# A change to a kernel

A Trainium2 kernel in raw Bass. Each change is traced through the code before it is run; then its result is given, and at the end why.

## The inputs

From the reference program:

~~~python
kernel_name = 'mk_adaln_d1_jaxref_r8_8630c1'
_drawn_inputs = setup_inputs
def setup_inputs(seed: int=0):
    np.random.seed(seed)
    _w = jnp.asarray
    def _L0_attn_setup():
        import jax, jax.numpy as jnp
        import numpy as np
        H = 256
        NH = 16
        HD = H // NH
        WINDOW = 128
        EPS = 1e-06
        ROPE_THETA = 10000.0
        def _rms_norm(x, w):
            var = jnp.mean(x * x, axis=-1, keepdims=True)
            return x * jax.lax.rsqrt(var + EPS) * w
        def _rope(x, offset=0):
            S = x.shape[-2]
            pos = jnp.arange(offset, offset + S, dtype=jnp.float32)
            inv_freq = 1.0 / ROPE_THETA ** (jnp.arange(0, HD, 2, dtype=jnp.float32) / HD)
            freqs = pos[:, None] * inv_freq[None, :]
            cos = jnp.cos(freqs)[None, None]
            sin = jnp.sin(freqs)[None, None]
            x1, x2 = jnp.split(x, 2, axis=-1)
            return jnp.concatenate([x1 * cos - x2 * sin, x2 * cos + x1 * sin], axis=-1)
        key = jax.random.key(seed)
        k1, k2, k3 = jax.random.split(key, 3)
        B, S = (2, 256)
        return {'hidden_states': jax.random.normal(k1, (B, S, H), dtype=jnp.float32), 'w_qkv': jax.random.normal(k2, (3 * H, H), dtype=jnp.float32) * (1.0 / np.sqrt(H)), 'q_norm_w': jnp.ones((H,), dtype=jnp.float32), 'k_norm_w': jnp.ones((H,), dtype=jnp.float32), 'w_o': jax.random.normal(k3, (H, H), dtype=jnp.float32) * (1.0 / np.sqrt(H))}
    _L0_attn_in = _L0_attn_setup()
    def _L0_ffn_setup():
        import jax, jax.numpy as jnp
        import numpy as np
        TOP_K = 2
        key = jax.random.key(seed)
        ks = jax.random.split(key, 5)
        B, T, D, E, H = (4, 256, 256, 8, 176)
        s = 1.0 / np.sqrt(D)
        sh = 1.0 / np.sqrt(H)
        return {'x': jax.random.normal(ks[0], (B, T, D), dtype=jnp.float32), 'Wg': jax.random.normal(ks[1], (E, D), dtype=jnp.float32) * s, 'W1': jax.random.normal(ks[2], (E, H, D), dtype=jnp.float32) * s, 'W2': jax.random.normal(ks[3], (E, H, D), dtype=jnp.float32) * s, 'W3': jax.random.normal(ks[4], (E, D, H), dtype=jnp.float32) * sh}
    _L0_ffn_in = _L0_ffn_setup()
    _L0_c = _w((lambda *s: np.random.randn(*s).astype(np.float32) * 0.05)(8, 256))
    _L0_wmod = _w((lambda *s: np.random.randn(*s).astype(np.float32) * 0.05)(256, 6 * 256) * 256 ** (-0.5))
    _d = {'L0_attn_hidden_states': _L0_attn_in['hidden_states'], 'L0_attn_w_qkv': _L0_attn_in['w_qkv'], 'L0_attn_q_norm_w': _L0_attn_in['q_norm_w'], 'L0_attn_k_norm_w': _L0_attn_in['k_norm_w'], 'L0_attn_w_o': _L0_attn_in['w_o'], 'L0_ffn_Wg': _L0_ffn_in['Wg'], 'L0_ffn_W1': _L0_ffn_in['W1'], 'L0_ffn_W2': _L0_ffn_in['W2'], 'L0_ffn_W3': _L0_ffn_in['W3'], 'L0_c': _L0_c, 'L0_wmod': _L0_wmod}
    _x0 = _d['L0_attn_hidden_states']
    _d['L0_attn_hidden_states'] = jax.random.normal(jax.random.fold_in(jax.random.key(seed), 1), (8, 512, 256), dtype=_x0.dtype)
    del _x0
    return _d
def setup_inputs(seed=0):
    import zlib
    import numpy as np
    out = dict(_drawn_inputs(seed))
    spreads = {'L0_attn_q_norm_w': (1.0, 0.6), 'L0_attn_k_norm_w': (1.0, 0.6)}
    factors = {}
    for name, (base, spread) in spreads.items():
        noise = np.random.default_rng([zlib.crc32(name.encode()), seed]).standard_normal(out[name].shape)
        drawn = base * np.exp(spread * noise) if base else spread * noise
        out[name] = jnp.asarray(drawn.astype(out[name].dtype))
    for name, factor in factors.items():
        out[name] = (out[name] * factor).astype(out[name].dtype)
    return out
~~~

## The kernel

This version passes the check below. Parts that the changes do not touch are left out, as marked.

~~~python
from contextlib import ExitStack
import numpy as np
import concourse.bass as bass
from concourse import mybir
F32 = mybir.dt.float32
F32R = mybir.dt.float32r
BF16 = mybir.dt.bfloat16
F16 = mybir.dt.float16
ACT = mybir.ActivationFunctionType
ALU = mybir.AluOpType
AX_X = mybir.AxisListType.X
P = 128
B, S, D = 8, 512, 256
T = S // P
KD = D // P
NH, HD = 16, 16
WINDOW = 128
E, HID = 8, 176
FH = E * HID
NC = FH // P
HALVES = 2
HH = NH // HALVES
PAIRS = HH // 2
G = 2
UNITS = G * T
# ... lines 26 to 32 stand in the diff
LATE_STEPS = 1 + KD
ROUTE_STEPS = 11
WCOLS = 2 * FH * KD
W3COLS = NC * D
# ... lines 37 to 39 left out
NU = HALVES * UNITS
TURN_AT = {0: 2, 2: 3}
MAX_AT = {1: 1, 3: 2, 5: 3}
MAX_ROWS_AT = 6
# ... lines 44 to 53 stand in the diff
def ring_jobs():
    def queries(half, t):
# ... lines 56 to 67 stand in the diff
        if PV_LAG <= u < NU + PV_LAG:
            jobs += [("pv", u - PV_LAG)]
        if u in TURN_AT:
            jobs += turned(1, TURN_AT[u])
        if u in MAX_AT:
# ... lines 73 to 78 stand in the diff
            jobs += [("oT", u - OUT_AT)]
        if u == NU:
# ... lines 81 to 93 stand in the diff
    def before(self):
        return Row(self.base, self.shift - 1)
    def after(self):
        return Row(self.base, self.shift + 1)
    def index(self):
        return self.base + self.shift
    def exists(self):
        return not isinstance(self.base, int) or 0 <= self.base + self.shift < B
class Event:
    def __init__(self, sem, per_row, step=1, ahead=0):
        self.sem, self.per_row, self.step, self.ahead = sem, per_row, step, ahead
    def grant(self, eng):
        eng.sem_inc(self.sem, self.per_row * self.step)
    def at(self, row, k):
        more = ((row.shift + self.ahead) * self.per_row + k + 1) * self.step
        return row.base * (self.per_row * self.step) + more
def last_on(ring, slot, count):
    return max(n for n in range(count) if n % ring == slot)
def build(nc, x, w_qkv_t, q_norm, k_norm, w_o_t, w_g_t, w_ffn, c_t, w_mod, rope, gates, out):
    ctx = ExitStack()
    with ctx:
        def sb(name, shape, dt=F32):
            return ctx.enter_context(nc.sbuf_tensor(name, shape, dt))
        def before(name, shape):
            with nc.sbuf_tensor(name, shape, F32) as buffer:
                return buffer
# ... lines 120 to 123 left out
        def event(name, per_row, step=1, ahead=0):
            return Event(sem(name), per_row, step, ahead)
# ... lines 126 to 130 left out
        wg = sb("wg", [P, 2, KD, E], F32R)
        wg_raw = sb("wg_raw", [P, KD, E])
        ident = sb("ident", [P, P])
# ... lines 134 to 136 left out
        few_rows = sb("few_rows", [P, FH], F32R)
# ... lines 138 to 160 left out
        h2 = sb("h2", [P, 2, KD, S], F32R)
        h2_bf = sb("h2_bf", [P, KD, S], BF16)
        square = sb("square", [P, 2, D])
        logits_t = square.rearrange("p s c -> p (s c)")[0:E, :]
# ... lines 165 to 174 left out
        k_t = [sb("k_t", [P, PAIRS, S], F32R)[:, :, :], h1.rearrange("p s k c -> p (s k) c")]
# ... lines 176 to 186 left out
        logits = sb("logits", [P, T, E])
        top1 = sb("top1", [P, T])
        shifted = sb("shifted", [P, T, E])
        exps = sb("exps", [P, T, E])
        beats = sb("beats", [P, T, E, E])
        ties = sb("ties", [P, T, E, E])
        rank = sb("rank", [P, T, E])
        route_sum = sb("route_sum", [P, T])
# ... lines 195 to 203 stand in the diff
        raw_o = attn.rearrange("p t h d -> p (t h d)")[:, 0:KD * D].rearrange("p (k c) -> p k c", k=KD)
        raw_mod = [raw_mod0[:, :], probs.rearrange("p r h c -> p (r h c)")[:, 0:6 * D]]
        flat = xn.rearrange("p t c -> p (t c)")
        gate_rows = [gated_proj.rearrange("p t c -> p (t c)")[0:B, :], flat[0:B, 0:2 * D], flat[0:B, 2 * D:4 * D]]
        ring = [psum(f"ring{n}") for n in range(RING)]
        ps_a, ps_b = psum("ps_a"), psum("ps_b")
# ... lines 210 to 227 left out
        gb_loaded = event("gb_loaded", 1, 16)
        max_rows_set = event("max_rows_set", 4, 16)
        kept = event("kept", 1)
# ... lines 231 to 236 stand in the diff
        normed = [event(f"normed{n}", 1) for n in range(2)]
        modulated = [event(f"modulated{n}", KD) for n in range(2)]
        h_split = [event(f"h_split{n}", KD) for n in range(2)]
# ... lines 240 to 265 left out
        logits_t_out = event("logits_t_out", 1)
        logits_out = event("logits_out", 1)
        shifted_out = event("shifted_out", 1)
# ... lines 269 to 276 stand in the diff
        a_read = event("a_read", NC, ahead=1)
        b_read = event("b_read", NC, ahead=1)
        weighed = event("weighed", NC, ahead=1)
        g_hi_out = event("g_hi_out", NC)
        g_lo_out = event("g_lo_out", NC, ahead=1)
# ... lines 282 to 286 left out
        def p_lo_wait(eng, row, unit):
            half, n = divmod(unit, UNITS)
            if n in ON_POOL:
                eng.wait_ge(p_lo_pool.sem, p_lo_pool.at(row, half * len(ON_POOL) + ON_POOL.index(n)))
            else:
                on_dve = [m for m in range(UNITS) if m not in ON_POOL]
# ... lines 293 to 298 stand in the diff
                n -= RING
                if n < 0:
                    row, n = row.before(), last_on(RING, SLOT[job] % RING, len(JOBS))
# ... lines 302 to 310 stand in the diff
                eng.wait_ge(modulated[1].sem, modulated[1].at(row, at[0]))
            if kind == "qk":
                eng.wait_ge(qk_weighted.sem, qk_weighted.at(next_row, at[0]))
            if kind == "v":
                eng.wait_ge(v_sub.sem, v_sub.at(next_row, at[0]))
            if kind == "qT":
                eng.wait_ge(q_t_out.sem, q_t_out.at(row, at[0] * T + at[1]))
            if kind == "kT":
                eng.wait_ge(k_t_out.sem, k_t_out.at(row, at[0] * T + at[1]))
            if kind == "max":
                eng.wait_ge(maxed.sem, maxed.at(row, (at[0] * T + at[1]) * 2 * G + at[2]))
            if kind == "mT":
                eng.wait_ge(max_t_out.sem, max_t_out.at(row, at[0]))
            if kind == "st":
                eng.wait_ge(exped.sem, exped.at(row, at[0] * 2 + at[1]))
            if kind == "pv":
                eng.wait_ge(pv_read.sem, pv_read.at(row, at[0]))
            if kind == "oT":
                eng.wait_ge(attn_t_lo.sem, attn_t_lo.at(row, at[0]))
            if kind == "op":
                eng.wait_ge(proj_read.sem, proj_read.at(row, at[0]))
# ... lines 332 to 335 left out
        def y_before(eng, f, m):
            if m >= 2:
                eng.wait_ge(y_done.sem, y_done.at(f, m - 2))
            else:
                eng.wait_ge(y_done.sem, y_done.at(f.before(), last_on(2, m, NC)))
        def low_probs(eng, row, unit, done):
            nq = queries(unit)
            eng.wait_ge(p_hi_out.sem, p_hi_out.at(row, unit))
            eng.tensor_tensor(p_lo[:, unit % 3, :, 0:nq], probs[:, unit % 2, :, 0:nq], p_hi[:, unit % 3, :, 0:nq],
                              ALU.subtract).then_inc(done.sem, 1)
# ... lines 346 to 348 left out
        def run(place, point):
            for n in places_at(point):
                place(n)
        block = ctx.enter_context(nc.Block())
        @block.sync
        def _(sp):
# ... lines 355 to 372 left out
            def attention(row):
                if row.after().exists():
                    sp.wait_ge(normed[0].sem, normed[0].at(row, 0))
                    sp.nop(nofuse=True)
                    sp.dma_start(x_early[:, :, :], x[row.after().index()]).then_inc(x_early_loaded.sem, 16)
                if row.before().exists():
                    sp.wait_ge(kept.sem, kept.at(row.before(), 0))
# ... lines 380 to 388 left out
                if row.before().exists():
                    store(row.before())
                    sp.wait_ge(y_read.sem, y_read.at(row.before(), 1))
# ... lines 392 to 401 left out
        def _(pool):
# ... lines 403 to 441 left out
            def early_tile(row, t):
# ... lines 443 to 445 left out
                pool.tensor_tensor(
                    heads(by_sin[:, t % 2, :]), heads(weighted[:, t % 2, :]),
                    sin[:, t, :].unsqueeze(1).broadcast_to((P, 4 * NH, HD // 2)), ALU.mult).then_inc(sin_done.sem, 1)
                pool.wait_ge(v_mid.sem, v_mid.at(row, t))
                pool.tensor_tensor(v_parts[:, t, :, 2 * HD:3 * HD], v_rest[:, t % 2, :, :],
                                   v_parts[:, t, :, HD:2 * HD], ALU.subtract).then_inc(v_done.sem, 1)
# ... lines 452 to 460 left out
            def attention(row, place):
                next_row = row.after()
# ... lines 463 to 466 left out
                for u in range(END):
                    if u < NU and u % UNITS in ON_POOL:
                        low_probs(pool, row, u, p_lo_pool)
                    if u == STATS_AT and next_row.exists():
                        layer_norm(next_row, 0)
                    run(place, ("unit", u))
                    t = u - NU - 3
                    if 0 <= t < T and next_row.exists():
                        early_tile(next_row, t)
                    if u == OUT_AT + T + 1:
                        layer_norm(row, 1)
                for n in range(2):
                    run(place, ("end", n))
            def split_piece(place):
                n, odd = divmod(place, 2)
                if odd or n >= PIECES:
                    return
                pool.wait_ge(piece_hi, n + 1)
                a, z = n * PIECE, (n + 1) * PIECE
                low = w12_lo[:, a:z] if z <= WCOLS else w3_lo[:, a - WCOLS:z - WCOLS]
                pool.tensor_tensor(low, raw_ffn[:, n % 2, :], w_hi[:, a:z].bitcast(F32),
# ... lines 488 to 504 stand in the diff
            attention(Row(0), split_piece)
            g_lo_out.grant(pool)
            weighed.grant(pool)
# ... lines 508 to 510 left out
            for place in range(PLACES):
                experts(Row(B - 1), place)
        @block.scalar
        def _(act):
            act.wait_ge(mod_loaded, 16 * (1 + KD))
            act.activation(ct_tmp[:, :, :], ct[:, :, :], ACT.Exp, scale=-1.0).then_inc(silu_exp, 1)
# ... lines 517 to 522 left out
            def modulate(row, which):
                for k in range(KD):
                    job = ("ln", k) if which else ("early ln", k)
                    if which:
                        act.wait_ge(ring_full.sem, ring_full.at(row, JOB[job]))
                    else:
                        act.wait_ge(early_full.sem, early_full.at(row, EARLY_JOB[job]))
# ... lines 530 to 532 left out
                    act.activation(h_f32[:, :], bank(job)[:, :], ACT.Identity,
                                   scale=cmod[:, 2 * which, k, b], bias=cmod[:, 2 * which + 1, k, b])\
# ... lines 535 to 547 left out
            def v_middle(row, t):
                act.wait_ge(v_sub.sem, v_sub.at(row, t))
                act.activation(v_parts[:, t, :, HD:2 * HD], v_rest[:, t % 2, :, :], ACT.Copy).then_inc(v_mid.sem, 1)
            def max_out(row, half):
                act.wait_ge(ring_full.sem, ring_full.at(row, JOB[("mT", half)]))
                act.activation(neg_max_t, bank(("mT", half))[0:HH, :], ACT.Copy, scale=-1.0).then_inc(max_t_out.sem, 1)
            def attention(row, place, routing):
                next_row = row.after()
# ... lines 556 to 571 left out
                for u in range(END):
# ... lines 573 to 579 left out
                    run(place, ("unit", u))
                    if 0 <= u - OUT_AT < T:
                        t = u - OUT_AT
                        act.wait_ge(ring_full.sem, ring_full.at(row, JOB[("oT", t)]))
                        act.activation(attn_t[:, t % 2, 0, :, :],
                                       bank(("oT", t))[:, 0:D].rearrange("p (k c) -> p k c", k=KD), ACT.Copy)\
                            .then_inc(attn_t_hi.sem, 1)
                    if next_row.exists():
                        if u == NU:
                            modulate(next_row, 0)
                        if 0 <= u - NU - 3 < T:
                            early_tile(next_row, u - NU - 3)
                        if 0 <= u - NU - 4 < T:
                            v_middle(next_row, u - NU - 4)
                if next_row.exists():
                    v_middle(next_row, T - 1)
                run(place, ("end", 0))
                modulate(row, 1)
# ... lines 598 to 611 stand in the diff
                    act.wait_ge(qk_rstd_ready.sem, qk_rstd_ready.at(row, t // 2))
                act.wait_ge(rotated.sem, rotated.at(row, t))
                if half * T + t >= 2:
                    act.wait_ge(ring_full.sem, ring_full.at(row, JOB[("kT", *divmod(half * T + t - 2, T))]))
                for s, dst in ((0, q_parts[:, slot, :, 0:2 * HD].rearrange("p h (r d) -> p h r d", r=2)),
                               (1, k_parts[:, slot, :, :].rearrange("p h (r d) -> p h r d", d=HD)[:, :, 0:3:2, :])):
                    src = rot[:, 2 * s + half, t, :].rearrange("p (h d) -> p h d", d=HD)
                    ins = act.activation(dst, src.unsqueeze(2).broadcast_to((P, HH, 2, HD)), ACT.Copy,
                                         scale=qk_rstd[:, t, s:s + 1])
                ins.then_inc(qk_hi.sem, 1)
            def transposed_out(row, half, t):
                at = slice(t * P, (t + 1) * P)
                for job, dst, done in (("qT", q_t[half][:, :, at], q_t_out), ("kT", k_t[half][:, :, at], k_t_out)):
                    act.wait_ge(ring_full.sem, ring_full.at(row, JOB[(job, half, t)]))
                    act.activation(dst, bank((job, half, t))[:, :].rearrange("p (a c) -> p a c", a=PAIRS), ACT.Copy)\
                        .then_inc(done.sem, 1)
            def exp_unit(row, unit):
                nq = queries(unit)
                for a in range(2):
                    act.wait_ge(ring_full.sem, ring_full.at(row, JOB[("st", unit, a)]))
                    if a == 0:
                        if unit >= 2:
                            p_lo_wait(act, row, unit - 2)
                        elif row.before().exists():
                            p_lo_wait(act, row.before(), NU - 2 + unit)
                    act.activation(probs[:, unit % 2, 2 * a:2 * a + 2, 0:nq],
                                   bank(("st", unit, a))[:, :].rearrange("p (r c) -> p r c", r=2)[:, :, 0:nq],
                                   ACT.Exp).then_inc(exped.sem, 1)
            def high_probs(row, unit):
                nq = queries(unit)
                act.wait_ge(exped.sem, exped.at(row, 2 * unit + 1))
                if unit >= 2:
                    act.wait_ge(ring_full.sem, ring_full.at(row, JOB[("pv", unit - 2)]))
                act.activation(p_hi[:, unit % 3, :, 0:nq], probs[:, unit % 2, :, 0:nq], ACT.Copy)\
                    .then_inc(p_hi_out.sem, 1)
            def split_piece(place):
                n, odd = divmod(place, 2)
                if odd or n >= PIECES:
                    return
                act.wait_ge(piece_loaded[n % 2], 16 * (n // 2 + 1))
                act.activation(w_hi[:, n * PIECE:(n + 1) * PIECE], raw_ffn[:, n % 2, :],
                               ACT.Copy).then_inc(piece_hi, 1)
                if 1 <= n < PIECES - 1:
                    act.wait_ge(piece_lo, n)
                    load_piece(n + 1)
            def experts(f, place):
# ... lines 658 to 682 stand in the diff
                v_middle(Row(0), t)
            attention(Row(0), split_piece, lambda stage: None)
            with act.Fori(0, B - 2) as r:
                f = Row(r, 0)
                attention(Row(r, 1), lambda place: experts(f, place), lambda stage: router(f, stage))
            f = Row(B - 2)
            attention(Row(B - 1), lambda place: experts(f, place), lambda stage: router(f, stage))
            for stage in range(3):
                router(Row(B - 1), stage)
            for place in range(PLACES):
                experts(Row(B - 1), place)
        @block.vector
        def _(dve):
# ... lines 696 to 704 left out
            dve.tensor_tensor(ct[:, :, :], ct[:, :, :], ct_tmp[:, :, :], ALU.mult).then_inc(silu_done, 1)
# ... lines 706 to 762 left out
            def early_tile(row, t, step):
# ... lines 764 to 767 left out
                dve.tensor_tensor(w2, bank(("qk", t))[:, :], norm_w[:, :], ALU.mult).then_inc(qk_weighted.sem, 1)
# ... lines 769 to 771 left out
                dve.tensor_tensor(v_rest[:, t % 2, :, :], bank(("v", t))[:, 0:D].rearrange("p (h d) -> p h d", d=HD),
                                  v_parts[:, t, :, 0:HD], ALU.subtract).then_inc(v_sub.sem, 1)
# ... lines 774 to 785 left out
            def residual(row, t):
                if t == 0:
                    dve.wait_ge(x_loaded.sem, x_loaded.at(row, 1))
                dve.wait_ge(ring_full.sem, ring_full.at(row, JOB[("op", t)]))
# ... lines 790 to 794 left out
            def attention(row, place, routing, keep, finish):
                next_row = row.after()
                early, late = counted(early_step, next_row, EARLY_STEPS), counted(late_step, row, LATE_STEPS)
# ... lines 798 to 801 left out
                for t in range(T):
                    run(place, ("tile", t, 0))
                    if t >= 1:
                        maxima(row, 0, t - 1)
                    low_qk(row, *divmod(t + 2, T))
                    run(place, ("tile", t, 1))
                maxima(row, 0, T - 1)
                low_qk(row, 1, 2)
                maxima(row, 1, 0)
# ... lines 811 to 816 stand in the diff
                        maxima(row, 1, MAX_AT[u])
                    if next_row.exists():
                        if u == STATS_AT:
                            dve.wait_ge(x_early_loaded.sem, x_early_loaded.at(next_row, 0))
# ... lines 821 to 827 stand in the diff
                        residual(row, u - OUT_AT - 2)
                    if 0 <= u - OUT_AT < T:
                        t = u - OUT_AT
                        dve.wait_ge(attn_t_hi.sem, attn_t_hi.at(row, t))
                        dve.tensor_tensor(attn_t[:, t % 2, 1, :, :],
                                          bank(("oT", t))[:, 0:D].rearrange("p (k c) -> p k c", k=KD),
                                          attn_t[:, t % 2, 0, :, :].bitcast(F32), ALU.subtract).then_inc(attn_t_lo.sem, 1)
                    if u == NU and next_row.exists():
                        ln_split(next_row, 0, early)
                    if u - OUT_AT - 2 == T - 1:
                        dve.wait_ge(resid.sem, resid.at(row, T - 1))
                        ln_stats(row, 1, x_sb, late)
                    if next_row.exists() and 0 <= u - NU - 3 < T:
                        early_tile(next_row, u - NU - 3, early)
                    if next_row.exists() and 0 <= u - NU - 4 < T:
                        early_turn(next_row, u - NU - 4)
                ln_normalise(row, 1, x_sb)
                if next_row.exists():
                    early_turn(next_row, T - 1)
                run(place, ("end", 0))
# ... lines 848 to 859 left out
            def maxima(row, half, t):
                nk = 2 * P if t else P
                for u in range(2 * G):
                    g, a = divmod(u, 2)
                    dve.wait_ge(ring_full.sem, ring_full.at(row, JOB[("max", half, t, u)]))
                    dve.nop(nofuse=True)
                    for r in range(2):
                        m = PAIRS * a + 2 * g + r
                        scores = bank(("max", half, t, u))[:, 2 * P * r:2 * P * r + nk]
# ... lines 869 to 871 left out
            def attend(row, unit):
                t, slot = unit % T, unit % 2
                dve.wait_ge(ring_full.sem, ring_full.at(row, JOB[("pv", unit)]))
                sums = bank(("pv", unit))[:, 0:4 * V3].rearrange("p (h c) -> p h c", c=V3)
# ... lines 876 to 878 left out
                dve.wait_ge(pv_read.sem, pv_read.at(row, unit))
                h = unit // T * 4
                dve.tensor_tensor(attn[:, t, h:h + 4, :], pv_sum[:, slot, :, :],
# ... lines 882 to 889 stand in the diff
                dve.tensor_tensor(shifted[:, :, :], logits[:, :, :], top1[:, :].unsqueeze(2).broadcast_to((P, T, E)),
                                  ALU.subtract).then_inc(shifted_out.sem, 1)
                other = logits[:, :, :].unsqueeze(2).broadcast_to((P, T, E, E))
                own = logits[:, :, :].unsqueeze(3).broadcast_to((P, T, E, E))
                dve.tensor_tensor(beats[:, :, :, :], other, own, ALU.is_gt)
                step(dve.tensor_tensor(ties[:, :, :, :], other, own, ALU.is_equal))
                step(dve.tensor_tensor(ties[:, :, :, :], ties[:, :, :, :],
                                       earlier[:, :, :].unsqueeze(1).broadcast_to((P, T, E, E)), ALU.mult))
# ... lines 898 to 901 left out
                step(dve.tensor_tensor(route[:, :, :], exps[:, :, :], rank[:, :, :], ALU.mult))
                step(dve.tensor_reduce(route_sum[:, :], route[:, :, :], AX_X, ALU.add))
                step(dve.reciprocal(route_sum[:, :], route_sum[:, :]))
                step(dve.tensor_tensor(route[:, :, :], route[:, :, :],
                                       route_sum[:, :].unsqueeze(2).broadcast_to((P, T, E)), ALU.mult))
                step(dve.tensor_copy(route_parts[:, :, 0, :], route[:, :, :]))
                dve.tensor_tensor(route_parts[:, :, 1, :], route[:, :, :], route_parts[:, :, 0, :].bitcast(F32),
                                  ALU.subtract).then_inc(route_out.sem, 1)
            def experts(f, place):
# ... lines 911 to 922 stand in the diff
                dve.tensor_copy(x1[:, :, :], x_sb[:, :, :]).then_inc(kept.sem, 1)
            def finish(f):
                dve.wait_ge(y_done.sem, y_done.at(f, NC - 1))
                dve.wait_ge(gb_loaded.sem, gb_loaded.at(f, 0))
                for b in range(2):
                    if b:
                        dve.wait_ge(final.sem, final.at(f, 0))
                    dve.tensor_tensor(gated_proj[:, :, :], ps_y[b][:, :].rearrange("p (t c) -> p t c", t=2),
                                      gb[:, :].unsqueeze(1).broadcast_to((P, 2, D)), ALU.mult).then_inc(y_read.sem, 1)
# ... lines 932 to 958 left out
        def _(pe):
# ... lines 960 to 976 left out
            def products(dst, stationary, moving, signal=None):
                for k in range(KD):
                    for n, (s, m) in enumerate(SPLIT):
                        ins = pe.matmul(dst, stationary(s, k), moving(m, k), start=(k == 0 and n == 0),
                                        stop=(k == KD - 1 and n == len(SPLIT) - 1))
                return ins
            def layer_norm_transposes(row, which):
                pe.wait_ge(normed[which].sem, normed[which].at(row, 0))
                now = row if which else row.before()
                for k in range(KD):
                    job = ("ln", k) if which else ("early ln", k)
# ... lines 988 to 1005 left out
            def attention(row, place, routing):
                next_row = row.after()
# ... lines 1008 to 1024 left out
                for u in range(END):
# ... lines 1026 to 1039 left out
                    if 0 <= u - OUT_AT - 2 < T:
                        job, slot = ("op", u - OUT_AT - 2), u % 2
                        pe.wait_ge(attn_t_lo.sem, attn_t_lo.at(row, u - OUT_AT - 2))
                        bank_free(pe, row, job)
                        products(bank(job)[:, 0:D], lambda s, k: attn_t[:, slot, s, k, :],
                                 lambda m, k: wo[:, m, k, :]).then_inc(ring_full.sem, 1)
                    if 0 <= u - OUT_AT < T:
                        t = u - OUT_AT
                        job = ("oT", t)
                        pe.wait_ge(attn_out.sem, attn_out.at(row, NU - T + t))
                        bank_free(pe, row, job)
                        for k in range(KD):
                            ins = pe.transpose(bank(job)[:, k * P:(k + 1) * P],
                                               attn[:, t, k * HH:(k + 1) * HH, :].rearrange("p h d -> p (h d)"), ident[:, :])
                        ins.then_inc(ring_full.sem, 1)
                    if next_row.exists():
                        if u == NU:
                            layer_norm_transposes(next_row, 0)
                        if 0 <= u - NU - 3 < T:
                            project(next_row, u - NU - 3)
                run(place, ("end", 0))
# ... lines 1061 to 1083 stand in the diff
                for job, parts in (("qT", q_parts), ("kT", k_parts)):
                    bank_free(pe, row, (job, half, t))
                    for p in range(PAIRS):
                        ins = pe.transpose(bank((job, half, t))[:, p * P:(p + 1) * P],
                                           parts[:, slot, 2 * p:2 * p + 2, :].rearrange("p h c -> p (h c)").bitcast(F32),
                                           ident[:, :])
                    ins.then_inc(ring_full.sem, 1)
            def query_scores(row, half, t):
# ... lines 1092 to 1094 left out
                for u in range(2 * G):
                    g, a = divmod(u, 2)
                    job, rows = ("max", half, t, u), slice(64 * a, 64 * a + 64)
                    bank_free(pe, row, job)
                    for r in range(2):
                        ins = pe.matmul(bank(job)[:, 2 * P * r:2 * P * r + nk], q_t[half][rows, 2 * g + r, t * P:(t + 1) * P],
                                        k_t[half][rows, 2 * g + r, first * P:(t + 1) * P], start=True, stop=True)
                    ins.then_inc(ring_full.sem, 1)
            def key_scores(row, unit, a):
                half, n = divmod(unit, UNITS)
                (g, j), nq, rows = divmod(n, T), queries(n), slice(64 * a, 64 * a + 64)
                job = ("st", unit, a)
                bank_free(pe, row, job)
                pe.matmul(bank(job)[:, :].rearrange("p (r c) -> p r c", r=2)[:, :, 0:nq], ident_bf[:, :],
                          band_t[:, :, 0:nq], start=True, stop=False)
                for r in range(2):
                    ins = pe.matmul(bank(job)[:, 2 * P * r:2 * P * r + nq], k_t[half][rows, 2 * g + r, j * P:(j + 1) * P],
                                    q_t[half][rows, 2 * g + r, j * P:j * P + nq], start=False, stop=(r == 1))
                ins.then_inc(ring_full.sem, 1)
            def probs_times_v(row, unit):
                job, t = ("pv", unit), unit % T
# ... lines 1116 to 1118 left out
                bank_free(pe, row, job)
                for h in range(4):
                    r, a = divmod(h, 2)
                    todo = [(p, u, at) for u, at in ([(unit - 1, P)] if t else []) + [(unit, 0)] for p in (p_hi, p_lo)]
                    for i, (p, u, at) in enumerate(todo):
                        tile = t - (at > 0)
                        ins = pe.matmul(bank(job)[:, h * V3:(h + 1) * V3], p[:, u % 3, 2 * a + r, at:at + P],
                                        v_parts[:, tile, unit // T * 4 + h, :],
# ... lines 1127 to 1145 stand in the diff
                        pe.matmul(dst[:, :], w_hi[:, at:at + P], h2[:, 0, k, :], start=first, stop=False)
# ... lines 1147 to 1152 stand in the diff
                    pe.wait_ge(y_read.sem, y_read.at(f.before(), 1))
                w3_hi = w_hi[:, WCOLS + c * D:WCOLS + (c + 1) * D]
                for t in range(T):
                    tokens = slice(t * P, (t + 1) * P)
                    for n, (g, w) in enumerate(((g_hi, w3_hi), (g_hi, w3_lo[:, c * D:(c + 1) * D]), (g_lo, w3_hi))):
                        ins = pe.matmul(ps_y[t // 2][:, t % 2 * D:(t % 2 + 1) * D], g[:, c % 2, tokens], w,
                                        start=(c == 0 and n == 0 and t % 2 == 0), stop=(c == NC - 1 and n == 2),
                                        skip_group_check=True)
                ins.then_inc(y_done.sem, 1)
# ... lines 1162 to 1169 stand in the diff
            attention(Row(0), lambda place: None, lambda stage: None)
            y_done.grant(pe)
            pe.wait_ge(piece_hi, PIECES)
            pe.wait_ge(piece_lo, PIECES)
            with pe.Fori(0, B - 2) as r:
                f = Row(r, 0)
                attention(Row(r, 1), lambda place: experts(f, place), lambda stage: router(f, stage))
            f = Row(B - 2)
            attention(Row(B - 1), lambda place: experts(f, place), lambda stage: router(f, stage))
            for stage in range(3):
                router(Row(B - 1), stage)
            for place in range(PLACES):
# ... lines 1182 to 1215 left out
~~~

## The check

Each version is built for the chip and then run in the instruction-level simulator with its race detector on. The run must end, and the outputs must be finite and agree with the reference within bounds. A version can fail by a data race, a semaphore race, a deadlock, NaN or inf, wrong values, a read of memory that it has not written, or a refusal by the build. The simulator fills memory that was never written with NaN and refuses most reads of bytes that still belong to an earlier tile.

## Change 1, to the kernel above

~~~diff
--- before.py
+++ after.py
@@ -26,7 +26,7 @@
 V3 = 3 * HD + 1
 RING = 4
 PIECES = NC + 1
-PLACES = 2 * NC + 4
+PLACES = 2 * NC + 6
 PV_LAG = 2
 ON_POOL = (0, 2, 4, 6)
 EARLY_STEPS = 1 + KD + T
@@ -44,10 +44,10 @@
 STATS_AT, NORM_AT = 8, 11
 OUT_AT = NU
 END = NU + T + 3
-POINTS = [("tile", 1, 1), ("tile", 2, 0), ("tile", 2, 1), ("tile", 3, 0), ("tile", 3, 1), ("gap",)]
-POINTS += [("unit", u) for u in (0, 2, 4, 6, 7, 8, 10, 12, 14)]
+POINTS = [("tile", 0, 0), ("tile", 1, 1), ("tile", 2, 0), ("tile", 2, 1), ("tile", 3, 0), ("tile", 3, 1), ("gap",)]
+POINTS += [("unit", u) for u in (0, 2, 4, 5, 6, 7, 8, 10, 11, 12, 14, 15)]
 POINTS += [("unit", u) for u in (16, 17, 18, 19, 20, 21, 22)]
-POINTS += [("end", 0), ("end", 1), ("end", 1), ("end", 1)]
+POINTS += [("end", 0), ("end", 1)]
 assert len(POINTS) == PLACES and ("end", 1) not in POINTS[:2 * NC - 1]
 def places_at(point):
     return [n for n, at in enumerate(POINTS) if at == point]
@@ -56,12 +56,21 @@
         return [("max", half, t, u) for u in range(2 * G)]
     def turned(half, t):
         return [("qT", half, t), ("kT", half, t)]
-    jobs = []
+    def spread(point):
+        return [("w", n // 2) for n in places_at(point) if n % 2 and n // 2 < NC]
+    jobs = [("lg",)]
     for t in range(T):
         jobs += turned(0, t)
+        if t == 0:
+            jobs += [("lgT",)]
+        jobs += spread(("tile", t, 0))
         if t >= 1:
             jobs += queries(0, t - 1)
+        if t == 1:
+            jobs += [("wT",)]
+        jobs += spread(("tile", t, 1))
     jobs += queries(0, T - 1) + turned(1, 0) + [("mT", 0)] + turned(1, 1) + queries(1, 0)
+    jobs += spread(("gap",))
     for u in range(END):
         if u < NU:
             jobs += [("st", u, a) for a in range(2)]
@@ -73,6 +82,7 @@
             jobs += queries(1, MAX_AT[u])
         if u == MAX_ROWS_AT:
             jobs += [("mT", 1)]
+        jobs += spread(("unit", u))
         if 0 <= u - OUT_AT - 2 < T:
             jobs += [("op", u - OUT_AT - 2)]
         if 0 <= u - OUT_AT < T:
@@ -81,13 +91,16 @@
             jobs += [("early ln", k) for k in range(KD)]
         if 0 <= u - NU - 3 < T:
             jobs += [("qk", u - NU - 3), ("v", u - NU - 3)]
-    jobs += [("ln", k) for k in range(KD)]
+    jobs += spread(("end", 0)) + [("ln", k) for k in range(KD)] + spread(("end", 1))
     return jobs
 JOBS = ring_jobs()
 SLOT = {job: n for n, job in enumerate(JOBS)}
 EARLY = ("early ln", "qk", "v")
 EARLY_JOB = {job: n for n, job in enumerate(j for j in JOBS if j[0] in EARLY)}
-JOB = {job: n for n, job in enumerate(j for j in JOBS if j[0] not in EARLY)}
+LATE = ("lg", "lgT", "wT", "w")
+LATE_JOB = {job: n for n, job in enumerate(j for j in JOBS if j[0] in LATE)}
+JOB = {job: n for n, job in enumerate(j for j in JOBS if j[0] not in EARLY + LATE)}
+assert not any(job[0] in LATE for job in JOBS[-RING:])
 class Row:
     def __init__(self, base, shift=0):
         self.base, self.shift = base, shift
@@ -195,9 +208,9 @@
         route = sb("route", [P, T, E])
         route_parts = sb("route_parts", [P, T, 2, E], F32R)
         route_t = sb("route_t", [2 * E, S], F32R)
-        gated = sb("gated", [P, 2, S])
+        gated = sb("gated", [P, 3, S])
         raw_ffn = before("raw_ffn", [P, 2, PIECE])
-        w_spread = sb("w_spread", [P, 2, S])
+        w_spread = sb("w_spread", [P, S])
         g_hi = sb("g_hi", [P, 2, S], F32R)
         g_lo = sb("g_lo", [P, 2, S], F32R)
         raw_qkv = rot.rearrange("p b t c -> p (b t c)")[:, 0:KD * 3 * D].rearrange("p (k c) -> p k c", k=KD)
@@ -231,6 +244,7 @@
         stored = event("stored", 1, 16, ahead=1)
         ring_full = event("ring_full", len(JOB))
         early_full = event("early_full", len(EARLY_JOB))
+        late_full = event("late_full", len(LATE_JOB))
         stats_ready = [event(f"stats_ready{n}", 1) for n in range(2)]
         var_ready = [event(f"var_ready{n}", 1) for n in range(2)]
         rstd_ready = [event(f"rstd_ready{n}", 1) for n in range(2)]
@@ -269,8 +283,7 @@
         exps_out = event("exps_out", 1)
         route_out = event("route_out", 1)
         route_t_out = event("route_t_out", 1)
-        router_full = event("router_full", 3)
-        ffn_full = event("ffn_full", 3 * NC)
+        ffn_full = event("ffn_full", 2 * NC)
         w_out = event("w_out", NC)
         y_done = event("y_done", NC, ahead=1)
         tanh_out = event("tanh_out", NC)
@@ -293,6 +306,8 @@
                 eng.wait_ge(p_lo_dve.sem, p_lo_dve.at(row, half * len(on_dve) + on_dve.index(n)))
         def bank(job):
             return ring[SLOT[job] % RING]
+        def late(eng, f, job):
+            eng.wait_ge(late_full.sem, late_full.at(f, LATE_JOB[job]))
         def bank_free(eng, row, job):
             n = SLOT[job]
             while True:
@@ -302,9 +317,17 @@
                 if not row.exists() and not row.after().exists():
                     return
                 kind, *at = JOBS[n]
-                if (row.after() if kind in EARLY else row).exists():
+                if (row.after() if kind in EARLY else row.before() if kind in LATE else row).exists():
                     break
-            next_row = row.after()
+            next_row, f = row.after(), row.before()
+            if kind == "lg":
+                eng.wait_ge(logits_t_out.sem, logits_t_out.at(f, 0))
+            if kind == "lgT":
+                eng.wait_ge(logits_out.sem, logits_out.at(f, 0))
+            if kind == "wT":
+                eng.wait_ge(route_t_out.sem, route_t_out.at(f, 0))
+            if kind == "w":
+                eng.wait_ge(w_out.sem, w_out.at(f, at[0]))
             if kind == "early ln":
                 eng.wait_ge(modulated[0].sem, modulated[0].at(next_row, at[0]))
             if kind == "ln":
@@ -488,17 +511,20 @@
                                    ALU.subtract).then_inc(piece_lo, 1)
             def experts(f, place):
                 c, odd = divmod(place - 1, 2)
-                if c < NC and not odd:
-                    pool.wait_ge(w_out.sem, w_out.at(f, c))
-                    pool.wait_ge(b_read.sem, b_read.at(f, c))
-                    pool.tensor_tensor(gated[:, c % 2, :], gated[:, c % 2, :], w_spread[:, c % 2, :], ALU.mult)\
+                if odd:
+                    return
+                if 0 <= c - 2 < NC:
+                    m = c - 2
+                    pool.wait_ge(g_hi_out.sem, g_hi_out.at(f, m))
+                    y_before(pool, f, m)
+                    pool.tensor_tensor(g_lo[:, m % 2, :], gated[:, m % 3, :], g_hi[:, m % 2, :].bitcast(F32),
+                                       ALU.subtract).then_inc(g_lo_out.sem, 1)
+                if 0 <= c - 1 < NC:
+                    m = c - 1
+                    pool.wait_ge(w_out.sem, w_out.at(f, m))
+                    pool.wait_ge(b_read.sem, b_read.at(f, m))
+                    pool.tensor_tensor(gated[:, m % 3, :], gated[:, m % 3, :], w_spread[:, :], ALU.mult)\
                         .then_inc(weighed.sem, 1)
-                c -= 1
-                if 0 <= c < NC and not odd:
-                    pool.wait_ge(g_hi_out.sem, g_hi_out.at(f, c))
-                    y_before(pool, f, c)
-                    pool.tensor_tensor(g_lo[:, c % 2, :], gated[:, c % 2, :], g_hi[:, c % 2, :].bitcast(F32),
-                                       ALU.subtract).then_inc(g_lo_out.sem, 1)
             layer_norm(Row(0), 0)
             for t in range(T):
                 early_tile(Row(0), t)
@@ -598,14 +624,14 @@
                 run(place, ("end", 1))
             def router(f, stage):
                 if stage == 0:
-                    act.wait_ge(router_full.sem, router_full.at(f, 0))
-                    act.activation(logits_t, ps_a[0:E, :], ACT.Copy).then_inc(logits_t_out.sem, 1)
+                    act.wait_ge(late_full.sem, late_full.at(f, LATE_JOB[("lg",)]))
+                    act.activation(logits_t, bank(("lg",))[0:E, :], ACT.Copy).then_inc(logits_t_out.sem, 1)
                 if stage == 1:
                     act.wait_ge(shifted_out.sem, shifted_out.at(f, 0))
                     act.activation(exps[:, :, :], shifted[:, :, :], ACT.Exp).then_inc(exps_out.sem, 1)
                 if stage == 2:
-                    act.wait_ge(router_full.sem, router_full.at(f, 2))
-                    act.activation(route_t[:, :], ps_a[0:2 * E, :], ACT.Copy).then_inc(route_t_out.sem, 1)
+                    act.wait_ge(late_full.sem, late_full.at(f, LATE_JOB[("wT",)]))
+                    act.activation(route_t[:, :], bank(("wT",))[0:2 * E, :], ACT.Copy).then_inc(route_t_out.sem, 1)
             def high_qk(row, half, t):
                 slot = (half * T + t) % 2
                 if half == 0 and t % 2 == 0:
@@ -658,25 +684,26 @@
                 c, odd = divmod(place, 2)
                 if odd:
                     return
-                if c < NC:
-                    act.wait_ge(ffn_full.sem, ffn_full.at(f, 3 * c))
-                    if c >= 2:
-                        act.wait_ge(weighed.sem, weighed.at(f, c - 2))
+                if 0 <= c - 1 < NC:
+                    m = c - 1
+                    act.wait_ge(late_full.sem, late_full.at(f, LATE_JOB[("w", m)]))
+                    if m:
+                        act.wait_ge(weighed.sem, weighed.at(f, m - 1))
                     else:
-                        act.wait_ge(weighed.sem, weighed.at(f.before(), last_on(2, c, NC)))
-                    act.activation(w_spread[:, c % 2, :], ps_a[:, :], ACT.Copy).then_inc(w_out.sem, 1)
-                if 1 <= c <= NC:
-                    m = c - 1
+                        act.wait_ge(weighed.sem, weighed.at(f.before(), NC - 1))
+                    act.activation(w_spread[:, :], bank(("w", m))[:, :], ACT.Copy).then_inc(w_out.sem, 1)
+                if 0 <= c - 2 < NC:
+                    m = c - 2
                     act.wait_ge(weighed.sem, weighed.at(f, m))
                     y_before(act, f, m)
-                    act.activation(g_hi[:, m % 2, :], gated[:, m % 2, :], ACT.Copy).then_inc(g_hi_out.sem, 1)
+                    act.activation(g_hi[:, m % 2, :], gated[:, m % 3, :], ACT.Copy).then_inc(g_hi_out.sem, 1)
                 if c < NC:
-                    act.wait_ge(ffn_full.sem, ffn_full.at(f, 3 * c + 2))
-                    if c >= 2:
-                        act.wait_ge(g_lo_out.sem, g_lo_out.at(f, c - 2))
+                    act.wait_ge(ffn_full.sem, ffn_full.at(f, 2 * c))
+                    if c >= 3:
+                        act.wait_ge(g_lo_out.sem, g_lo_out.at(f, c - 3))
                     else:
-                        act.wait_ge(g_lo_out.sem, g_lo_out.at(f.before(), last_on(2, c, NC)))
-                    act.activation(gated[:, c % 2, :], ps_a[:, :], ACT.Tanh, scale=0.5).then_inc(tanh_out.sem, 1)
+                        act.wait_ge(g_lo_out.sem, g_lo_out.at(f.before(), last_on(3, c, NC)))
+                    act.activation(gated[:, c % 3, :], ps_a[:, :], ACT.Tanh, scale=0.5).then_inc(tanh_out.sem, 1)
             modulate(Row(0), 0)
             for t in range(T):
                 early_tile(Row(0), t)
@@ -811,6 +838,7 @@
                 low_qk(row, 1, 3)
                 run(place, ("gap",))
                 for u in range(END):
+                    run(place, ("unit", u))
                     if PV_LAG <= u < NU + PV_LAG:
                         attend(row, u - PV_LAG)
                     if u in MAX_AT:
@@ -821,7 +849,6 @@
                             ln_stats(next_row, 0, x_early, early)
                         if u == NORM_AT:
                             ln_normalise(next_row, 0, x_early)
-                    run(place, ("unit", u))
                     if u < NU and u % UNITS not in ON_POOL:
                         low_probs(dve, row, u, p_lo_dve)
                     if 0 <= u - OUT_AT - 2 < T:
@@ -882,8 +909,8 @@
                                   pv_rden[:, slot, :].unsqueeze(2).broadcast_to((P, 4, HD)), ALU.mult).then_inc(attn_out.sem, 1)
             def router(f):
                 row, step = f, counted(route_step, f, ROUTE_STEPS)
-                dve.wait_ge(router_full.sem, router_full.at(row, 1))
-                dve.tensor_copy(logits[:, :, :], ps_a[:, 0:T * E].rearrange("p (t e) -> p t e", e=E))\
+                dve.wait_ge(late_full.sem, late_full.at(row, LATE_JOB[("lgT",)]))
+                dve.tensor_copy(logits[:, :, :], bank(("lgT",))[:, 0:T * E].rearrange("p (t e) -> p t e", e=E))\
                     .then_inc(logits_out.sem, 1)
                 dve.wait_ge(logits_out.sem, logits_out.at(row, 0))
                 step(dve.tensor_reduce(top1[:, :], logits[:, :, :], AX_X, ALU.max))
@@ -911,12 +938,12 @@
                 c, odd = divmod(place, 2)
                 if not odd or c >= NC:
                     return
-                g = gated[:, c % 2, :]
+                g = gated[:, c % 3, :]
                 dve.wait_ge(tanh_out.sem, tanh_out.at(f, c))
                 dve.scalar_tensor_tensor(out=g, in0=g, scalar=1.0, in1=ps_a[:, :], op0=ALU.add, op1=ALU.mult)\
                     .then_inc(a_read.sem, 1)
                 dve.wait_ge(a_read.sem, a_read.at(f, c))
-                dve.wait_ge(ffn_full.sem, ffn_full.at(f, 3 * c + 1))
+                dve.wait_ge(ffn_full.sem, ffn_full.at(f, 2 * c + 1))
                 dve.tensor_tensor(g, g, ps_b[:, :], ALU.mult).then_inc(b_read.sem, 1)
             def keep(f):
                 dve.wait_ge(stored.sem, stored.at(f.before(), 0))
@@ -1061,23 +1088,22 @@
                 layer_norm_transposes(row, 1)
                 run(place, ("end", 1))
             def router(f, stage):
+                job = (("lg",), ("lgT",), ("wT",))[stage]
+                bank_free(pe, f.after(), job)
                 if stage == 0:
                     pe.wait_ge(h_split[1].sem, h_split[1].at(f, KD - 1))
-                    pe.wait_ge(a_read.sem, a_read.at(f.before(), NC - 1))
-                    products(ps_a[0:E, :], lambda s, k: wg[:, s, k, :], lambda m, k: h2[:, m, k, :])\
-                        .then_inc(router_full.sem, 1)
+                    ins = products(bank(job)[0:E, :], lambda s, k: wg[:, s, k, :], lambda m, k: h2[:, m, k, :])
                 if stage == 1:
                     pe.wait_ge(logits_t_out.sem, logits_t_out.at(f, 0))
                     pe.nop(nofuse=True)
                     for t in range(T):
-                        ins = pe.transpose(ps_a[:, t * E:(t + 1) * E], logits_t[:, t * P:(t + 1) * P], ident[0:E, 0:E])
-                    ins.then_inc(router_full.sem, 1)
+                        ins = pe.transpose(bank(job)[:, t * E:(t + 1) * E], logits_t[:, t * P:(t + 1) * P], ident[0:E, 0:E])
                 if stage == 2:
                     pe.wait_ge(route_out.sem, route_out.at(f, 0))
                     for t in range(T):
-                        ins = pe.transpose(ps_a[0:2 * E, t * P:(t + 1) * P],
+                        ins = pe.transpose(bank(job)[0:2 * E, t * P:(t + 1) * P],
                                            route_parts[:, t, :, :].rearrange("p s e -> p (s e)").bitcast(F32), ident[:, :])
-                    ins.then_inc(router_full.sem, 1)
+                ins.then_inc(late_full.sem, 1)
             def transpose_qk(row, half, t):
                 slot = (half * T + t) % 2
                 pe.wait_ge(qk_lo.sem, qk_lo.at(row, half * T + t))
@@ -1127,19 +1153,11 @@
                                         start=(i == 0), stop=(i == len(todo) - 1))
                 ins.then_inc(ring_full.sem, 1)
             def hidden(f, c):
-                if c:
-                    pe.wait_ge(a_read.sem, a_read.at(f, c - 1))
-                else:
-                    pe.wait_ge(route_t_out.sem, route_t_out.at(f, 0))
-                pe.matmul(ps_a[:, :], few_rows[0:2 * E, c * P:(c + 1) * P], route_t[:, :],
-                          start=True, stop=True).then_inc(ffn_full.sem, 1)
-                for n, dst in ((1, ps_b), (0, ps_a)):
-                    if n == 0:
-                        pe.wait_ge(w_out.sem, w_out.at(f, c))
-                    elif c:
-                        pe.wait_ge(b_read.sem, b_read.at(f, c - 1))
+                for n, (dst, free) in enumerate(((ps_a, a_read), (ps_b, b_read))):
+                    if c:
+                        pe.wait_ge(free.sem, free.at(f, c - 1))
                     else:
-                        pe.wait_ge(b_read.sem, b_read.at(f.before(), NC - 1))
+                        pe.wait_ge(free.sem, free.at(f.before(), NC - 1))
                     for k in range(KD):
                         at = k * 2 * FH + n * FH + c * P
                         first, last = k == 0, k == KD - 1
@@ -1147,6 +1165,12 @@
                         pe.matmul(dst[:, :], w_hi[:, at:at + P], h2[:, 1, k, :], start=False, stop=False)
                         ins = pe.matmul(dst[:, :], w12_lo[:, at:at + P], h2_bf[:, k, :], start=False, stop=last)
                     ins.then_inc(ffn_full.sem, 1)
+            def spread_weights(f, c):
+                if c == 0:
+                    pe.wait_ge(route_t_out.sem, route_t_out.at(f, 0))
+                bank_free(pe, f.after(), ("w", c))
+                pe.matmul(bank(("w", c))[:, :], few_rows[0:2 * E, c * P:(c + 1) * P], route_t[:, :],
+                          start=True, stop=True).then_inc(late_full.sem, 1)
             def add_to_y(f, c):
                 pe.wait_ge(g_lo_out.sem, g_lo_out.at(f, c))
                 if c == 0:
@@ -1162,8 +1186,10 @@
             def experts(f, place):
                 if place % 2 == 0 and place // 2 < NC:
                     hidden(f, place // 2)
-                if place % 2 and place >= 5:
-                    add_to_y(f, (place - 5) // 2)
+                if place % 2 and place // 2 < NC:
+                    spread_weights(f, place // 2)
+                if place % 2 and place >= 7:
+                    add_to_y(f, (place - 7) // 2)
             layer_norm_transposes(Row(0), 0)
             for t in range(T):
                 project(Row(0), t)
~~~

### Trace

1. The hunks, in order.
 - `PLACES` becomes 28 and `POINTS` is rewritten.
 - `ring_jobs` gains `lg`, `lgT`, `wT` and eleven `w` jobs. New `LATE` and `LATE_JOB`, and an assert on `JOBS[-RING:]`.
 - `gated` gets 3 slots and `w_spread` one.
 - `late_full` replaces `router_full`. `ffn_full` drops to 2·NC.
 - `bank_free` gains LATE kinds. `late` is a new helper.
 - Pool `experts`: indices c-1 and c-2, order swapped.
 - ACT `router` and `experts`: read ring banks, shifted by one chunk.
 - DVE: `run(unit)` moves ahead of `attend`; `router` and `experts` are re-indexed.
 - PE: `router` writes ring banks; `hidden` loses the spread matmul; `spread_weights` is new; `add_to_y` moves to place 2m+7.

2. Counts. FH = 8·176 = 1408, so NC = 11 and PLACES = 28. POINTS has 7+12+7+2 = 28, and ("end",1) is only index 27. The assert closes. Even places 0..20 run `hidden` 0..10, odd places 1..21 run `spread_weights` 0..10, and odd places 7..27 run `add_to_y` 0..10. The net SBUF size change is zero: `gated` adds S floats and `w_spread` loses S.

3. Ring positions (slot, bank = slot % 4). lg 0 (0), lgT 3 (3), wT 10 (2), w0 11 (3), w1 18 (2), w2 25 (1), w3 43 (3), w4 65 (1), w5 77 (1), w6 84 (0), w7 94 (2), w8 104 (0), w9 109 (1), w10 115 (3). The total is 132; the last four are qk3, v3 and two ln, so the second assert closes.

4. Does the row 0 to loop transition skip a wait? With `Row(r, 1)`, a negative n goes to `Row(r, 0)` and lands in the last four jobs, none of them LATE. LATE jobs never executed in row 0 are therefore never taken as the previous tenant by the first loop row. Inside row 0, `row.before().exists()` is false for LATE and the walk continues to an older job. This closes.

5. `gated` in three slots. Tanh c waits for `g_lo_out` of c-3; for c = 0, 1, 2 it waits for `last_on(3, c, 11)` = 9, 10, 8 of the row before. Pool's `g_lo` is the last reader of the slot, so this closes. `w_spread` in one slot: the writer of m waits for `weighed` m-1, and Pool's multiply is its only reader. Closed; for m = 0 it waits for chunk 10 of the row before.

6. `g_hi` and `g_lo` keep two slots. ACT writes `g_hi` m at place 2m+4 after `y_before` asks for `y_done` m-2, which PE issues at place 2m+3. Pool writes `g_lo` m at place 2m+5, and PE uses it at 2m+7. No cycle appears here.

7. Could a ring wait stall PE in the loop? Slot 15 (a `max` job, bank 3) needs w0 read by ACT at place 2. Slot 113 (pv15, bank 1) needs w9, read by ACT at place 20, unit 17; that needs `weighed` 8, done by Pool at place 19, which needs `b_read` 8 from DVE place 17. None of these needs pv15. Where PE and ACT call `routing` is among the left-out lines, so its order against slots 0, 3 and 10 is not examined.

8. Within an ordinary row, w5 (slot 77) steps back to slot 73, an `st` job of the same row, and waits for `exped`. Slot 69, a `max` job, stands between it and w4 as well. The bank's tenancy chain is complete there.

9. The tail after row 7: PE runs `router(Row(B - 1), stage)` and then `experts(Row(B - 1), place)`. Here `f.after()` is index 8. Does `bank_free` find the previous tenant? For lg, 0-4 < 0 moves to row 7, and skipping EARLY jobs 128, 124 and 120 gives op0 at 116: `proj_read` is waited. For lgT, slot 131 (ln) is waited. For wT, 10-4 = 6 stays in row 8, and `if not row.exists() and not row.after().exists(): return` fires: indices 8 and 9 are both outside `0 <= ... < B`. No wait is issued. Every w job in the tail returns likewise, its first step back being nonnegative.

10. Which tail reuses are ordered by other waits?
 - wT after ln in bank 2: `h_split[1]` follows `modulated`, and lg waited for it. Closed.
 - w0 after lgT in bank 3: DVE's `logits_out` leads through the route to `route_t_out`, waited at c == 0. w1 after wT in bank 2: the same wait. Closed.
 - w2 in bank 1 after op3: the projection is read before the layer norm that feeds h2. Closed by that chain.
 - w3 after w0, w4 after w2, w6 after lg, w7 after w1, w8 after w6, w9 after w5, w10 after w3: the gap between two w jobs is at least two chunks. `hidden(c)` waits for `a_read` c-1, which follows tanh c-1; ACT issues that tanh after the `w_spread` copy of c-2, and the Trainium skill's PSUM page gives ACT a strict FIFO queue. That is enough queue order for a gap of two; no semaphore result is needed beyond it to pursue step 11.

11. w5 after w4, both in bank 1, is a gap of one. PE writes w4 at place 9: `pe.matmul(bank(("w", c))[:, :], ...)`. ACT reads it at place 10 in `act.activation(w_spread[:, :], bank(("w", m))[:, :], ACT.Copy).then_inc(w_out.sem, 1)` with m = 4. PE writes w5 to the same bank at place 11, where `bank_free` returned with no wait.

 What PE has waited for by then: `a_read` 4 and `b_read` 4 in `hidden(f, 5)`, and `g_lo_out` 1 in `add_to_y(f, 1)`. `a_read` 4 needs tanh 4, issued by ACT at place 8, before the w4 copy at place 10. `b_read` 4 needs `a_read` 4 and `ffn_full` 2·4+1. `g_lo_out` 1 is older still. None depends on `w_out` 4. `add_to_y(f, 2)` comes after `spread_weights` at place 11, and its `g_lo_out` 2 would not reach w4 either.

 Conversely, the ACT copy of w4 waits only for `late_full` of w4 and `weighed` 3, neither of which is w5. So the read of w4 and the write of w5 are unordered in both directions. The twelve matmuls of `hidden(f, 5)` may let the copy finish first in time, but no semaphore says so. The Trainium skill's PSUM page makes a TensorE write beside a ScalarE read of one bank and quadrant an error, and asks for a semaphore guard by bank.

12. Remaining places: after the DVE `run(unit)` move, place 21 (unit 18) needs tanh 10 from ACT place 20 at unit 17, so it does not block. The ring outputs stay within 512 fp32 columns, one bank. ACT, DVE and PE are the only users of the ring banks; Pool reads only SBUF.

13. Weighing: the loop's tenancy chain holds where its lines are printed, and the re-indexed SBUF slots hold. The fault is in the tail for the last row, where `bank_free` gives up on a row index of 8 and two consecutive spread matmuls share ring bank 1. It exists on every schedule as a missing order, and a detector of unordered accesses should report it even if timing leaves the numbers right. The forecast is a data race on PSUM.

Verdict before the run: it fails with a data race (chance of passing: 9 in 100).

### Result

The version deadlocked.

~~~text
DeadlockException: Deadlock detected!
simulate(): machine quiescent with 11 timeline(s) still parked — deadlock:
  Core 0: ACT waits for PE, PE waits for ACT.
  The program has branches, so an instruction said to be still to come may never run.
  Core 0: ACT is stuck at I-1134 (Activation, kernel.py:652): ring_full (Sem122) is 131 and must be >= 133. PE I-4728 (Matmult, kernel.py:1113) adds 1 on each pass of its loop, and PE is stuck in that loop at I-4929; 215 more instructions would add to it.
  Core 0: PE is stuck at I-4929 (Matmult, kernel.py:1126): w_out (Sem170) is 2 and must be >= 3. ACT I-1092 (Activation, kernel.py:694) adds 1 on each pass of its loop, and ACT is stuck in that loop at I-1134; 32 more instructions would add to it.
  Core 0: SP is stuck at I-112 (DMACopy, kernel.py:409): max_t_out (Sem152) is 2 and must be >= 3. ACT I-1142 (Activation, kernel.py:579) would add 1, but comes 4 instructions after I-1134, where ACT is stuck; 3 more instructions would add to it.
  Core 0: DVE is stuck at I-2852 (EventSemaphore, just before kernel.py:896): ring_full (Sem122) is 131 and must be >= 132. PE I-4728 (Matmult, k
~~~

## Trying a fix

JOB holds 132 - 14 - 10 = 108 jobs. ACT wants `ring_full` 133, index 24 of row 1: qT of half 1, tile 0. It stands at 131, so PE is at index 23, slot 29, bank 1, where `bank_free` asks for `w_out` 3, chunk 2. PE writes w2 at place 5, but the shifted ACT branch reads it at place 6, ("gap",), likely behind that transpose copy. The cut DVE line asks for 132, index 23. Slots 43/47 and 84/88 repeat this for w3 and w6 if ACT exponentiates before its unit place. Each copy belongs at the odd place of its write; moving POINTS alone disturbs more consumers. Step 11's tail race also stands: the early return must test `row.before()`.

~~~diff
--- before.py
+++ after.py
@@ -315,5 +315,5 @@
                 if n < 0:
                     row, n = row.before(), last_on(RING, SLOT[job] % RING, len(JOBS))
-                if not row.exists() and not row.after().exists():
+                if not row.exists() and not row.after().exists() and not row.before().exists():
                     return
                 kind, *at = JOBS[n]
@@ -684,13 +684,12 @@
                 c, odd = divmod(place, 2)
                 if odd:
+                    if c < NC:
+                        act.wait_ge(late_full.sem, late_full.at(f, LATE_JOB[("w", c)]))
+                        if c:
+                            act.wait_ge(weighed.sem, weighed.at(f, c - 1))
+                        else:
+                            act.wait_ge(weighed.sem, weighed.at(f.before(), NC - 1))
+                        act.activation(w_spread[:, :], bank(("w", c))[:, :], ACT.Copy).then_inc(w_out.sem, 1)
                     return
-                if 0 <= c - 1 < NC:
-                    m = c - 1
-                    act.wait_ge(late_full.sem, late_full.at(f, LATE_JOB[("w", m)]))
-                    if m:
-                        act.wait_ge(weighed.sem, weighed.at(f, m - 1))
-                    else:
-                        act.wait_ge(weighed.sem, weighed.at(f.before(), NC - 1))
-                    act.activation(w_spread[:, :], bank(("w", m))[:, :], ACT.Copy).then_inc(w_out.sem, 1)
                 if 0 <= c - 2 < NC:
                     m = c - 2
~~~

ACT copies chunk m at place 2m+1, the point where PE writes it, before either engine needs the bank's next tenant. The `weighed` m-1 that it needs comes from Pool at the same place and from DVE at place 2m-1, so no cycle appears. In the tail w5 now waits for `w_out` 4. Buffers and counts stay. The left-out order of ACT's tile places is the chief risk, then a left-out wait that the first deadlock hid. Chance of passing: 77 in 100.

The patched version passed the check.

The run confirms the order of the loop and the tail together (the patched version was not run on a chip). Neither hunk was tested alone, and the w3 and w6 cycles rest on left-out ACT lines. Reading at place 2m+1 cures the fault but gives up the place of slack between PE's write and ACT's copy. In the tail, step 10 already orders several reuses, so some new waits are redundant there.

## Why change 1 failed

A ring tenant may be read late only if its reader gets to the read without needing the bank's next tenant or anything that the writer issues after it. This follows from `bank_free` and PE's program order. Before the change the spread product went to `ps_a`, outside the ring, so no `max` or `st` job waited for its copy in `bank_free`; PE waited for it in `hidden`, and ACT made it at the same place.

The tail has a second fault: a bank's reuse must be ordered after the last reader, by its own wait or through others, also when that tenant belongs to the row before. A chip would hang in the first case too: the Trainium skill's page on hangs lists unsatisfiable semaphore waits as a cause.

The trace in hindsight. Step 7 stopped too early. It asked whether a ring wait could stall PE, tried only slots 15 and 113, and ended at "None of these needs pv15", which answers for slot 113 alone. Step 3 had the position of w2. One ring length further, and the printed `queries(0, T - 1) + turned(1, 0)` ahead of `spread(("gap",))`, pointed at the job to test.

Step 6's "No cycle appears here" covered only `g_hi` and `g_lo`. Step 13 was false where it put the fault in the tail alone: the loop's waits for earlier tenants are there, but one of them closes a cycle. It forecast a data race, while the run stopped in the first loop pass.

Steps 9 and 11 hold: the missing order in the tail follows from the printed lines. No run showed it, because the deadlock came first. Moving the copy of w4 to place 9 would not have supplied it, since the tanh that `a_read` 4 covers is still issued earlier, at place 8. In the patched version `bank_free` goes on to row 7 and waits for `w_out` 4.

To carry over. When a shared ring gains jobs, check for every new one the next job in its bank: the reader must reach its read without waiting, directly or through another engine, for that job or any that follows it. Check the tail separately, where the row index passes the last row.
